# A change to a kernel

A Trainium2 kernel in raw Bass. Each change is traced through the code before it is run; then its result is given, and at the end why.

## The inputs

The reference program's inputs, by name, type and shape:

~~~text
x: float32 [4, 256, 256]
itok_BxS_13_99985: int32 [4, 256]
ctx_2048: float32 [4, 256, 256]
itok_BxS_0_1023: int32 [4, 256]
mask_BxSx4224_bf0: bool [4, 256, 528]
L0_ffn_gate_w: float32 [256, 768]
L0_ffn_up_w: float32 [256, 768]
L0_ffn_down_w: float32 [768, 256]
L0_ffn_gate_scale: float32 [768]
L0_ffn_up_scale: float32 [768]
L0_ffn_down_scale: float32 [256]
L1_ffn_w1: float32 [704, 256]
L1_ffn_w2: float32 [256, 704]
L1_ffn_w3: float32 [704, 256]
L2_xattn_wq: float32 [256, 256]
L2_xattn_wk: float32 [256, 256]
L2_xattn_wv: float32 [256, 256]
L2_xattn_wo: float32 [256, 256]
L2_ffn_gate_w: float32 [1024, 256]
L2_ffn_gate_b: float32 [1024]
L2_ffn_val_w: float32 [1024, 256]
L2_ffn_val_b: float32 [1024]
L2_ffn_out_w: float32 [256, 1024]
L2_ffn_out_b: float32 [256]
L3_xattn_W_kvc: float32 [256, 64]
L3_xattn_W_dq: float32 [256, 96]
L3_xattn_W_uq: float32 [96, 2048]
L3_xattn_W_qr: float32 [96, 1024]
L3_xattn_W_uk: float32 [64, 2048]
L3_xattn_W_kr: float32 [64, 64]
L3_xattn_W_uv: float32 [64, 2048]
L3_xattn_W_o: float32 [2048, 256]
L3_ffn_gate_w: float32 [256, 64]
L3_ffn_gate_proj_w: float32 [64, 256, 96]
L3_ffn_up_proj_w: float32 [64, 256, 96]
L3_ffn_down_proj_w: float32 [64, 96, 256]
~~~

## The kernel

This version passes the check below. Parts that the changes do not touch are left out, as marked.

~~~python
from contextlib import ExitStack
import numpy as np
import concourse.bass as bass
from concourse import mybir
F32 = mybir.dt.float32
F32R = mybir.dt.float32r
BF16 = mybir.dt.bfloat16
F16 = mybir.dt.float16
FP8 = mybir.dt.float8e4
I32 = mybir.dt.int32
U32 = mybir.dt.uint32
ALU = mybir.AluOpType
ACT = mybir.ActivationFunctionType
AX = mybir.AxisListType
P = 128
# ... lines 16 to 18 left out
MAGIC = 12582912.0
HALF = 1536.0
MAGIC_HALF = MAGIC + 0x6600
FAR = -float(2.0 ** 100)
E7 = 64
CAP = 192
FIRST, LAST = 4, 62
LOWS = 5
ROW = 288
S8, W8, BASE = D, D + 8, D + 16
# ... lines 29 to 34 stand in the diff
WN = (("w1", 1408, 704 * 256), ("w3", 1408, 704 * 256), ("w2", 1536, 704 * 256), ("g2", 2048, 1 << 18),
      ("v2", 2048, 1 << 18), ("o2", 2048, 1 << 18))
def expert(n):
    shift = FIRST + E7 - LAST
    return n if n < FIRST else n + shift - FIRST if n < LAST else n - LAST + FIRST
class Count:
    def __init__(self, sem, base):
        self.sem, self.base = sem, base
    def at(self, n):
        return self.sem, self.base + n
# ... lines 45 to 59 left out
        self.nc, self.at = nc, at
# ... lines 61 to 73 left out
def memory(nc, ctx, m):
# ... lines 75 to 82 left out
    m.ident, m.ones, m.before = [a(n, [P, P]) for n in ("ident", "ones", "before")]
# ... lines 84 to 139 left out
    m.su2, m.ri2 = [[a(f"{n}2{i}", [P, 2, 4]) for i in range(2)] for n in ("su", "ri")]
# ... lines 141 to 179 left out
    a.at = al.at
# ... lines 181 to 204 left out
    m.p6n = [a(f"p6n{i}", [P, 4, 128]) for i in range(5)]
    m.mn6n, m.su6n, m.ri6n = [[a(f"{n}6n{i}", [P, 4]) for i in range(5)] for n in ("mn", "su", "ri")]
# ... lines 207 to 214 left out
    m.mn6, m.su6, m.ri6 = [[a(f"{n}6{i}", [P, 2]) for i in range(5)] for n in ("mn", "su", "ri")]
# ... lines 216 to 298 left out
    T.matmul(out, lh, rh, start=first, stop=False, **kw)
    T.matmul(out, lh, rl, start=False, stop=False, **kw)
    return T.matmul(out, ll, rh, start=False, stop=last, **kw)
def low_half(a, n):
    return a.bitcast(BF16).rearrange("p (n two) -> p n two", two=2)[:, 0:n, 0]
class Norm:
    def __init__(self, nc, m, sig, turned=True, rows=None, width=1.0, shifted=0, late=False):
# ... lines 306 to 313 left out
        V, m = self.nc.vector, self.m
# ... lines 315 to 319 left out
        V, m = self.nc.vector, self.m
# ... lines 321 to 323 left out
    def gpsimd_rstd(self, g):
        G, m = self.nc.gpsimd, self.m
        p = slice(2 * g, 2 * g + 2)
        G.wait_ge(*self.var.at(g + 1))
        G.tensor_tensor(m.rs[:, p], m.ve[:, p], m.neghalf[:], ALU.pow).then_inc(self.rstd.sem, 1)
    def vector_apply(self, g):
        V, m = self.nc.vector, self.m
# ... lines 331 to 359 left out
        T, m = self.nc.tensor, self.m
# ... lines 361 to 368 left out
    def scalar_high(self, g):
        A, m = self.nc.scalar, self.m
        A.wait_ge(*self.tr.at(g + 1))
        A.copy(m.HTh[:, :, 256 * g:256 * g + 256],
               m.B[g % 2][:].rearrange("p (c n) -> p c n", c=2)).then_inc(self.hth.sem, 1)
    def vector_low(self, g):
        V, m = self.nc.vector, self.m
        w = slice(256 * g, 256 * g + 256)
        V.wait_ge(*self.hth.at(g + 1))
        V.tensor_tensor(m.HTl[:, :, w], m.B[g % 2][:].rearrange("p (c n) -> p c n", c=2),
                        m.HTh[:, :, w].bitcast(F32), ALU.subtract).then_inc(self.htl.sem, 1)
    def vector_rest(self, x):
        self.vector_stats(7, x(7))
        self.vector_var(3)
        self.vector_low(2)
        self.vector_apply(3)
    def gpsimd(self):
        for g in range(4):
            self.gpsimd_rstd(g)
def begin(nc, io, m, sig):
# ... lines 389 to 395 left out
    def sync():
# ... lines 397 to 412 left out
        for e in range(expert(FIRST), E7, 8):
            n = min(8, E7 - e)
            S.dma_start(m.buf_in[e * CAP:(e + n) * CAP, :].rearrange("(p r) n -> p r n", r=2 * n),
                        m.zt[0:96, :].unsqueeze(1).to_broadcast([96, 2 * n, ROW])).then_inc(m.zeroed.sem, 16)
# ... lines 417 to 439 left out
def l0x(nc, io, m, sig):
    T, V, A, G, B = nc.tensor, nc.vector, nc.scalar, nc.gpsimd, m.B
    norm = m.norm = Norm(nc, m, sig, shifted=4, late=True)
# ... lines 443 to 447 left out
    ge, em, few = sig("segment", 4), sig("token_masks", 4), sig("places", 7)
# ... lines 449 to 451 left out
    upc, gatec, hidc, hidch, hidcl, downc = [sig(n, 2) for n in (
        "scores", "exps", "masked", "heads_hi", "heads_lo", "heads")]
# ... lines 454 to 459 left out
    def tensor_ranks():
# ... lines 461 to 464 left out
        T.matmul(B[7][:, 32:32 + 3 * NT], m.tot24[:].to_broadcast([3 * NT, P]), m.before[0:3 * NT, 0:3 * NT],
                 start=False, stop=True)
        T.matmul(B[7][:, 64:64 + 3 * NT], m.tot24[:].to_broadcast([3 * NT, P]), m.before[0:3 * NT, 1:1 + 3 * NT],
# ... lines 468 to 484 left out
    def tensor_up(n):
        T.wait_ge(*norm.htl.at(2 * n + 2))
        T.wait_ge(*m.ctl.at(1))
        for f in range(2):
            for c in range(2):
                i = mm3(T, B[2 + 2 * n + f][:], m.CTh[:, 3, c, f * 128:f * 128 + 128],
                        m.CTl[:, 3, c, f * 128:f * 128 + 128], m.HTh[:, c, n * 512:n * 512 + 512],
                        m.HTl[:, c, n * 512:n * 512 + 512], c == 0, c == 1)
            i.then_inc(up.sem, 1)
# ... lines 494 to 517 left out
    def tensor_down(n):
        T.wait_ge(*hidl.at(2 * n + 2))
        if n == 0:
            T.wait_ge(*norm.htl.at(4))
        for j in range(2):
            b = 4 * n + j
            for i2 in range(2):
                q = (2 * j + i2) * 128
                for f in range(2):
                    i = mm3(T, B[b][:, i2 * 256:i2 * 256 + 256], m.u0h[n][:, f, q:q + 128], m.u0l[n][:, f, q:q + 128],
                            m.CTh[:, 3, f, :], m.CTl[:, 3, f, :], f == 0, f == 1)
            i.then_inc(down.sem, 1)
# ... lines 530 to 534 left out
        for t in range(4 * n, 4 * n + 4):
            i = T.matmul(spread_bank(t), m.pickT[:, t, :], m.yc[2][:], start=True, stop=True)
            if t % 2:
                i.then_inc(spread.sem, 1)
    def tensor():
        T.wait_ge(*m.const.at(14))
        tensor_ranks()
        norm.tensor_turn(0)
        norm.tensor_turn(1)
        norm.tensor_turn(2)
# ... lines 545 to 558 stand in the diff
        nxt.tensor_turn(0)
        nxt.tensor_turn(1)
        m.l0f_up(0)
        T.wait_ge(*x.at(12))
    def scalar_context(k):
        if k == 0:
            A.wait_ge(*m.ld_ctxT3.at(16))
        if k == 1:
            A.wait_ge(*m.ld_ctxT.at(16))
        A.copy(m.CTh[:, order[k]], m.CT[:, order[k]]).then_inc(m.cth.sem, 1)
    def scalar_gate(n):
        for f in range(2):
            A.wait_ge(*up.at(2 * n + f + 1))
            if n:
                A.wait_ge(*hid.at(f + 1))
            A.activation(m.sl[f][:], B[2 + 2 * n + f][:], ACT.Silu).then_inc(gate.sem, 1)
    def scalar_high(n):
        for f in range(2):
            A.wait_ge(*hid.at(2 * n + f + 1))
            A.copy(m.u0h[n][:, f, :], m.u0[n][:, f, :]).then_inc(hidh.sem, 1)
# ... lines 579 to 594 left out
    def scalar():
        scalar_context(0)
        norm.scalar_high(0)
        norm.scalar_high(1)
        norm.scalar_apply(2)
        norm.scalar_apply(3)
        norm.scalar_high(2)
        norm.scalar_high(3)
        for k in range(1, 4):
            scalar_context(k)
# ... lines 605 to 619 stand in the diff
        nxt.scalar_high(1)
    def vector_masks():
        V.wait_ge(*m.ld_ids.at(16))
        V.tensor_copy(m.idf[:], m.ids[:]).then_inc(ge.sem, 1)
        V.wait_ge(*ge.at(1))
        for k in range(3):
            V.tensor_scalar(m.ge[:, k, :], m.idf[:], 3125.0 * (k + 1), None, ALU.is_ge).then_inc(ge.sem, 1)
        V.wait_ge(*ge.at(4))
        V.tensor_scalar(m.em[:, 0, :], m.ge[:, 0, :], -1.0, 1.0, ALU.mult, ALU.add).then_inc(em.sem, 1)
# ... lines 629 to 642 left out
    def vector_owners():
        ends = B[7][:, 64:64 + 3 * NT].rearrange("p (e t) -> p e t", t=NT)[:, :, NT - 1]
        V.tensor_scalar(m.under[:], ends, m.own[:, 0:1], None, ALU.is_gt).then_inc(few.sem, 1)
        V.tensor_scalar(m.bad[:, 2, :], B[7][:, 63 + 3 * NT:64 + 3 * NT].to_broadcast([P, NT]), float(FEW), BAD, ALU.is_gt,
# ... lines 647 to 653 left out
    def vector_hidden(n):
        for f in range(2):
            V.wait_ge(*gate.at(2 * n + f + 1))
            V.tensor_tensor(m.u0[n][:, f, :], B[2 + 2 * n + f][:], m.sl[f][:], ALU.mult).then_inc(hid.sem, 1)
# ... lines 658 to 691 left out
    def vector():
# ... lines 693 to 702 left out
        norm.vector_apply(1)
        norm.vector_low(0)
        vector_stats(6)
        vector_stats(7)
        norm.vector_low(1)
        vector_owners()
        norm.vector_low(2)
        norm.vector_low(3)
        V.wait_ge(*rowh.at(1))
# ... lines 712 to 723 stand in the diff
        vector_add(0)
        vector_add_few(0)
        vector_next(0)
        vector_add_few(1)
        vector_next(1)
        nxt.vector_apply(0)
        nxt.vector_apply(1)
        vector_add(1)
        nxt.vector_low(0)
        nxt.vector_low(1)
# ... lines 734 to 745 left out
    def gpsimd():
        norm.gpsimd_rstd(0)
        gpsimd_context(0)
        norm.gpsimd_rstd(1)
        norm.gpsimd_rstd(2)
        norm.gpsimd_shift(2)
        norm.gpsimd_rstd(3)
# ... lines 753 to 760 left out
        nxt.gpsimd_rstd(0)
        nxt.gpsimd_rstd(1)
    m.l0x_over = x.at(16)
    return {"tensor": tensor, "scalar": scalar, "vector": vector, "gpsimd": gpsimd}
def l0x_wide(nc, io, m, sig):
    T, V, A, G, B = nc.tensor, nc.vector, nc.scalar, nc.gpsimd, m.B
    norm = m.norm = Norm(nc, m, sig)
# ... lines 768 to 776 left out
    def tensor_up(k):
        n, e = divmod(k, 4)
        if e == 0:
            T.wait_ge(*norm.htl.at(2 * n + 2))
        if n == 0:
            T.wait_ge(*m.ctl.at(e + 1))
        for f in range(2):
            b = bank(k, f)
            for c in range(2):
                i = mm3(T, B[b][:], m.CTh[:, e, c, f * 128:f * 128 + 128], m.CTl[:, e, c, f * 128:f * 128 + 128],
                        m.HTh[:, c, n * 512:n * 512 + 512], m.HTl[:, c, n * 512:n * 512 + 512], c == 0, c == 1)
            i.then_inc(up.sem, 1)
    def tensor_down(k):
        n, e = divmod(k, 4)
        T.wait_ge(*hidl.at(2 * k + 2))
        for j in range(2):
            b = (0, 1, 6, 7)[(2 * k + j) % 4]
            if k == 0:
                T.wait_ge(*norm.htl.at(3 + j))
            if k == 6:
                T.wait_ge(*nxt.htl.at(1 + j))
            for i2 in range(2):
                q = (2 * j + i2) * 128
                for f in range(2):
                    i = mm3(T, B[b][:, i2 * 256:i2 * 256 + 256], m.u0h[k % 2][:, f, q:q + 128],
                            m.u0l[k % 2][:, f, q:q + 128], m.CTh[:, e, f, :], m.CTl[:, e, f, :], f == 0, f == 1)
            i.then_inc(down.sem, 1)
# ... lines 804 to 874 left out
    def vector():
# ... lines 876 to 881 left out
        norm.vector_low(0)
        vector_context(0)
        norm.vector_low(1)
# ... lines 885 to 890 left out
        for k in range(9):
# ... lines 892 to 899 left out
            if k == 7:
                nxt.vector_low(0)
                nxt.vector_low(1)
# ... lines 903 to 907 left out
            if k == 0:
                norm.vector_low(2)
                norm.vector_low(3)
# ... lines 911 to 922 left out
    def gpsimd():
        norm.gpsimd()
        for k in range(8):
# ... lines 926 to 929 left out
            if k == 5:
                nxt.gpsimd_rstd(0)
                nxt.gpsimd_rstd(1)
    m.l0x_over = hidl.at(16)
    return {"tensor": tensor, "scalar": scalar, "vector": vector, "gpsimd": gpsimd}
def l0f(nc, io, m, sig):
    T, V, A, G, S, B = nc.tensor, nc.vector, nc.scalar, nc.gpsimd, nc.sync, m.B
    norm = m.next_norm
# ... lines 938 to 940 left out
    m.norm = norm
# ... lines 942 to 947 left out
    before = m.l0x_over
# ... lines 949 to 963 left out
    def tensor_up(k):
        n, i6 = divmod(k, 6)
        bg, bu = 2 + 2 * (k % 2), 3 + 2 * (k % 2)
        if i6 == 0:
            T.wait_ge(*norm.htl.at(2 * n + 2))
        if k == 0:
            T.wait_ge(*m.w0r.at(3))
        if k >= 2:
            T.wait_ge(*hid.at(k - 1))
        c6 = slice(i6 * 128, i6 * 128 + 128)
        w = slice(n * 512, n * 512 + 512)
        for bank, wt in ((bg, gwv), (bu, uwv)):
            T.matmul(B[bank][:], wt[:, 0, c6], m.HTh[:, 0, w], start=True, stop=False)
            T.matmul(B[bank][:], wt[:, 0, c6], m.HTl[:, 0, w], start=False, stop=False)
            T.matmul(B[bank][:], wt[:, 1, c6], m.HTh[:, 1, w], start=False, stop=False)
            i = T.matmul(B[bank][:], wt[:, 1, c6], m.HTl[:, 1, w], start=False, stop=True)
        i.then_inc(up.sem, 1)
    def tensor_down(q):
        n, f = divmod(q, 6)
        T.wait_ge(*hidl.at(q + 1))
        if q == 0:
            T.wait_ge(*norm.htl.at(4))
        if q == 6:
            T.wait_ge(*scaled.at(4))
        for i in range(4):
            c = slice(i * 128, i * 128 + 128)
            T.matmul(B[down_bank[i]][:, 0:256], m.hh[:, q % 4, c], dwv[:, f, :], start=(f == 0), stop=False)
            r = T.matmul(B[down_bank[i]][:, 0:256], m.hl[:, q % 4, c], dwv[:, f, :], start=False, stop=(f == 5))
            if f == 5:
                r.then_inc(down.sem, 1)
        if f < 5:
            r.then_inc(part.sem, 1)
# ... lines 996 to 1026 left out
    def vector():
        V.wait_ge(*m.ld_scale.at(48))
        for k in range(12):
            if k < 2:
                norm.vector_apply(k + 2)
            if 2 <= k < 4:
                norm.vector_low(k)
# ... lines 1034 to 1053 left out
    def gpsimd():
        norm.gpsimd_rstd(2)
        norm.gpsimd_rstd(3)
        for k in range(12):
# ... lines 1058 to 1070 left out
            if k == 11:
                nxt.gpsimd_rstd(0)
                nxt.gpsimd_rstd(1)
    m.gpsimd_add, m.l0f_up = gpsimd_add, tensor_up
    return {"tensor": tensor, "scalar": scalar, "vector": vector, "gpsimd": gpsimd, "sync": sync}
def l1x(nc, io, m, sig):
    T, V, A, G, S, B = nc.tensor, nc.vector, nc.scalar, nc.gpsimd, nc.sync, m.B
    norm, prev = m.next_norm, m.xfinal
# ... lines 1079 to 1082 left out
    sc, nm, ex, tr = [sig(n, 32) for n in ("scores", "neg_max", "exps", "probs_T")]
    pt = sig("probs_T_sbuf", 32)
    pv, ri, rb, att = [sig(n, NT) for n in ("heads", "recip", "recip_sbuf", "heads_normed")]
# ... lines 1086 to 1150 left out
    def tensor_score(k):
# ... lines 1152 to 1158 left out
        else:
            T.wait_ge(*ex.at(2 * k - 2))
# ... lines 1161 to 1169 left out
    def tensor_turn(k):
        t, heads = pair(k)
        for i in heads:
            T.wait_ge(*ex.at(2 * k + i % 2 + 1))
# ... lines 1174 to 1180 left out
    def tensor_out(t):
        T.wait_ge(*pt.at(4 * t + 4))
        T.wait_ge(*ri.at(t + 1))
# ... lines 1184 to 1190 left out
        for mc in range(2):
            for i in range(4):
                ins = T.matmul(B[6][32 * i:32 * i + 32, 256 + 128 * mc:384 + 128 * mc],
                               m.ri2[t % 2][:, mc, i:i + 1].to_broadcast([P, 32]), m.ident[:], start=True, stop=True,
# ... lines 1195 to 1211 left out
    def scalar():
        ffn = m.ahead[704]
        for k in range(20):
# ... lines 1215 to 1232 left out
            for i in heads:
# ... lines 1234 to 1238 left out
                a.then_inc(ex.sem, 1)
# ... lines 1240 to 1246 left out
    def vector():
        ffn = m.ahead[704]
        for k in range(20):
# ... lines 1250 to 1258 left out
            if 2 <= k < 18 and k % 2 == 0:
                t = k // 2 - 1
                V.wait_ge(*ex.at(4 * t + 4))
                V.reciprocal(m.ri2[t % 2][:], m.su2[t % 2][:]).then_inc(ri.sem, 1)
# ... lines 1263 to 1300 left out
    def gpsimd():
        for k in range(20):
# ... lines 1303 to 1305 left out
            if k in (2, 3):
                norm.gpsimd_rstd(k)
# ... lines 1308 to 1317 left out
            if k in (9, 13, 17):
                nxt.gpsimd_rstd((k - 9) // 4)
# ... lines 1320 to 1323 left out
def bitffn(nc, io, m, sig, f, hid, names, kidx, missing, bias, beside):
    T, V, A, G, S, B = nc.tensor, nc.vector, nc.scalar, nc.gpsimd, nc.sync, m.B
    nh, nk = hid // 2, (hid + 127) // 128
    norm, prev = m.next_norm, m.xfinal
# ... lines 1328 to 1344 left out
    def tensor_up(t, halves=(0, 1)):
        T.wait_ge(*xqt.at(t + 1))
        if t == 0:
            T.wait_ge(*m.wq.at(6))
        if bias:
            T.wait_ge(*xr.at(t + 1))
        for c2 in halves:
            bg, bu = 2 + 2 * c2, 3 + 2 * c2
            w = slice(c2 * nh, c2 * nh + nh)
            if t:
                T.wait_ge(*hd.at(2 * (t - 1) + c2 + 1))
            for i, (bank, wt) in enumerate(((bg, wg), (bu, wu))):
                T.matmul(B[bank][:, 0:nh], f.xqt[t % 2][:, 0, :], wt[:, 0, w], start=True, stop=False)
                r = T.matmul(B[bank][:, 0:nh], f.xqt[t % 2][:, 1, :], wt[:, 1, w], start=False, stop=not bias)
                if bias:
                    r = T.matmul(B[bank][:, 0:nh], f.xr[t % 2][:], m.b9[:, i * hid + w.start:i * hid + w.stop],
                                 start=False, stop=True)
            r.then_inc(up.sem, 1)
# ... lines 1363 to 1387 left out
    def tensor_down(t):
        T.wait_ge(*hqt.at(t + 1))
        if t == 0 and bias:
            T.wait_ge(*m.latents_read)
        if t:
            T.wait_ge(*x.at(t))
        for c in range(nk):
            k = min(128, hid - 128 * c)
            i = T.matmul(B[7][:, 0:D], f.hqt[t % 2][0:k, c, :], wd[0:k, c, :], start=(c == 0), stop=(c == nk - 1))
        i.then_inc(dm.sem, 1)
# ... lines 1398 to 1413 left out
    def scalar_gate(t):
        if t % 2 == 0:
            A.wait_ge(*dg.at(t // 2 + 1))
        for c2 in range(2):
            A.wait_ge(*up.at(2 * t + c2 + 1))
            A.activation(f.sg[c2][:], B[2 + 2 * c2][:, 0:nh], ACT.Silu, scale=f.dg[:, t:t + 1]).then_inc(gate.sem, 1)
# ... lines 1420 to 1493 left out
    def vector():
# ... lines 1495 to 1498 left out
        for k in range(3, NT + 5):
# ... lines 1500 to 1511 left out
            if k in (10, 12):
                nxt.vector_low((k - 10) // 2)
# ... lines 1514 to 1517 left out
    def gpsimd_scales(t):
# ... lines 1519 to 1524 left out
        if bias:
            G.wait_ge(*rc.at(p + 1))
            for i, r in enumerate((f.rc, f.r1, f.r2)):
                G.tensor_copy(f.r9[:, w, 3 * i:3 * i + 3], r[:, w].unsqueeze(2).to_broadcast([P, 2, 3])).then_inc(
# ... lines 1529 to 1540 left out
    def gpsimd():
        norm.gpsimd_rstd(3)
        if bias:
            G.wait_ge(*m.biasld.at(48))
        for k in range(3, NT + 5):
# ... lines 1546 to 1551 left out
            if k in (7, 9, 11):
                nxt.gpsimd_rstd((k - 7) // 2)
# ... lines 1554 to 1562 left out
def l2x(nc, io, m, sig):
    T, V, A, G, S, B = nc.tensor, nc.vector, nc.scalar, nc.gpsimd, nc.sync, m.B
    norm, prev = m.next_norm, m.xfinal
# ... lines 1566 to 1569 left out
    sc, nm, bi, ex, ri, tr = [sig(n, NT) for n in ("scores", "neg_max", "exp_bias", "exps", "recip", "probs_T")]
# ... lines 1571 to 1628 left out
    def tensor_turn(k):
        b = 2 + k % 2
        T.wait_ge(*ex.at(k + 1))
# ... lines 1632 to 1680 left out
    def scalar():
# ... lines 1682 to 1688 left out
        for k in range(NT + 3):
# ... lines 1690 to 1699 left out
            if k < NT:
                A.wait_ge(*bi.at(k + 1))
                A.activation(m.p4[k % 2][:], B[k % 2][:], ACT.Exp, bias=m.bi4[:, k:k + 1], scale=SC4,
                             accum_out=m.su4[:, k:k + 1]).then_inc(ex.sem, 1)
# ... lines 1704 to 1713 left out
    def vector():
        ffn = m.ahead[1024]
        norm.vector_rest(prev)
        for i, src, hi, lo in projected():
            if i == 2:
                norm.vector_low(3)
            V.wait_ge(*pjh.at(i + 1))
            V.tensor_tensor(lo, src, hi.bitcast(F32), ALU.subtract).then_inc(pjl.sem, 1)
        for k in range(NT + 3):
# ... lines 1723 to 1732 left out
            if 1 <= k < NT + 1:
                q = k - 1
                g, j = divmod(q, 2)
                V.wait_ge(*ex.at(q + 1))
                V.reciprocal(m.ri4[:, q:q + 1], m.su4[:, q:q + 1]).then_inc(ri.sem, 1)
# ... lines 1738 to 1749 left out
            if k >= 4 and k % 2 == 0:
                g = k // 2 - 2
                V.wait_ge(*ri.at(2 * g + 2))
# ... lines 1753 to 1760 left out
    def gpsimd():
        ffn = m.ahead[1024]
        norm.gpsimd_rstd(3)
        m.gpsimd_weights()
        nxt.gpsimd_rstd(0)
        ffn.gpsimd_scales(0)
        nxt.gpsimd_rstd(1)
        ffn.gpsimd_scales(2)
        nxt.gpsimd_rstd(2)
# ... lines 1770 to 1785 left out
class Segments:
# ... lines 1787 to 1790 left out
    def vector(self):
        V, m, seg = self.nc.vector, self.m, self.seg
# ... lines 1793 to 1797 left out
        V.tensor_scalar(m.bad[:, 0, :], m.segf[:], 4.0 - (NEAR - 1), BAD, ALU.is_lt, ALU.mult).then_inc(seg.sem, 1)
        V.tensor_scalar(m.bad[:, 1, :], m.segf[:], 4.0, BAD, ALU.is_gt, ALU.mult).then_inc(seg.sem, 1)
def keys(nc, io, m, sig):
    T, V, A, G, S, B = nc.tensor, nc.vector, nc.scalar, nc.gpsimd, nc.sync, m.B
# ... lines 1802 to 1811 left out
    near = slice(0, NEAR)
# ... lines 1813 to 1824 left out
    def tensor(k):
# ... lines 1826 to 1837 left out
        if k == 9:
            T.wait_ge(*turned.at(2))
            for t in range(4):
                i = T.transpose(B[1][:, t * 64:t * 64 + 64], m.KL[low, t * NEAR:t * NEAR + NEAR], m.ident[low, low])
# ... lines 1842 to 1864 left out
    def vector(k):
        if k == 3:
            seg.vector()
        if k in (6, 7):
# ... lines 1869 to 1871 left out
            V.tensor_tensor(m.tk[k - 6][:].rearrange("p (a n) -> p a n", a=4),
                            B[1][:].rearrange("p (a n) -> p a n", a=4),
                            (m.cosk, m.sint)[k - 6][:, near].unsqueeze(1).broadcast_to([P, 4, NEAR]),
# ... lines 1875 to 1893 left out
def keys_wide(nc, io, m, sig):
    T, V, A, G, S, B = nc.tensor, nc.vector, nc.scalar, nc.gpsimd, nc.sync, m.B
# ... lines 1896 to 1905 left out
    cosk2 = m.cosk[:].unsqueeze(1).broadcast_to([P, 2, 256])
    sint2 = m.sint[:].unsqueeze(1).broadcast_to([P, 2, 256])
# ... lines 1908 to 2021 left out
def l3p(nc, io, m, sig):
    T, V, A, G, B = nc.tensor, nc.vector, nc.scalar, nc.gpsimd, m.B
    norm, prev = m.next_norm, m.xfinal
    m.norm = norm
# ... lines 2026 to 2101 left out
    def vector():
# ... lines 2103 to 2108 left out
        norm.vector_low(2)
        norm.vector_low(3)
# ... lines 2111 to 2115 left out
    def gpsimd():
        norm.gpsimd_rstd(3)
# ... lines 2118 to 2120 left out
def l3p_wide(nc, io, m, sig):
    T, V, A, G, B = nc.tensor, nc.vector, nc.scalar, nc.gpsimd, m.B
    norm, prev = m.next_norm, m.xfinal
    m.norm = norm
# ... lines 2125 to 2205 left out
    def vector():
# ... lines 2207 to 2212 left out
        norm.vector_low(2)
        norm.vector_low(3)
# ... lines 2215 to 2219 left out
        m.first_query["vector_low"]()
# ... lines 2221 to 2224 left out
    def gpsimd():
        norm.gpsimd_rstd(3)
# ... lines 2227 to 2229 left out
def l3x(nc, io, m, sig):
    T, V, A, G, B = nc.tensor, nc.vector, nc.scalar, nc.gpsimd, m.B
    prev_norm = m.norm
    x = m.x = sig("x", NT)
    done = m.xfinal = lambda t: x.at(t + 1)
    m.next_norm = Norm(nc, m, sig, rows=m.row7[:, :, 0:D])
    r, w7 = m.router, m.weights = Router(nc, io, m, sig), Weights(nc, io, m, sig)
    done = m.xfinal
    bank = B[5]
    m.cleared = sig("rows_cleared", 16 * 8)
# ... lines 2240 to 2251 stand in the diff
    def sync():
        S = nc.sync
        S.wait_ge(*m.qcl_done.at(2))
        r.sync()
        for e in range(FIRST):
            w7.sync_load(e)
        for i in range(8):
            S.dma_start(m.buf_out[1024 * i:1024 * i + 1024, :].rearrange("(p r) n -> p r n", r=8),
                        m.zt[:, 0:D].unsqueeze(1).to_broadcast([P, 8, D])).then_inc(m.cleared.sem, 16)
# ... lines 2261 to 2276 left out
    def tensor_score(k):
        w = slice(k // 8 * NEAR, k // 8 * NEAR + NEAR)
# ... lines 2279 to 2281 left out
            T.wait_ge(*m.keys_done)
            T.wait_ge(*m.joined.at(4))
        else:
            T.wait_ge(*mn.at(2 * k))
        for h in range(2):
            c = slice(h * 128, h * 128 + 128)
            for j, K in enumerate((m.KR, m.KL)):
                for s in range(2):
                    r = slice(64 * s, 64 * s + 64)
# ... lines 2291 to 2297 stand in the diff
            r = T.transpose(B[4][:, i * 128:i * 128 + 128], m.p6n[k % 5][:, i, :], m.ident[:])
        r.then_inc(tr.sem, 1)
    def tensor_out(k):
        T.wait_ge(*pt.at(k + 1))
        if k == 0:
            T.wait_ge(*m.rows_done.at(1))
        else:
            T.wait_ge(*oh.at(k))
        for s in range(2):
# ... lines 2307 to 2318 left out
    def tensor():
        for k in range(74):
            if 0 < k < 64 and k % 2 == 0:
                tensor_query(k // 2)
            if 8 <= k < 72 and k % 2 == 0:
                tensor_turn(k // 2 - 4)
            if 3 <= k < 67 and k % 2:
                tensor_score((k - 3) // 2)
            if 9 <= k < 73 and k % 2:
                tensor_out((k - 9) // 2)
            if k >= 11 and k % 2:
# ... lines 2330 to 2342 stand in the diff
        A.copy(m.Q6[q % 2][:, 1, :], B[1][:, 0:256]).then_inc(qlh.sem, 1)
    def scalar_exp(q, s):
        A.wait_ge(*mn.at(2 * q + s + 1))
        for i in (2 * s, 2 * s + 1):
            a = A.activation(m.p6n[q % 5][:, i, :], m.sc6n[q % 3][:, i, :], ACT.Exp, bias=m.mn6n[q % 5][:, i:i + 1],
                             scale=-1.0, accum_out=m.su6n[q % 5][:, i:i + 1])
        a.then_inc(ex.sem, 1)
    def scalar():
        for k in range(74):
            if 3 <= k < 67:
                scalar_exp((k - 3) // 2, (k - 3) % 2)
            if 0 < k < 64 and k % 2 == 0:
                scalar_query(k // 2)
            if 8 <= k < 72 and k % 2 == 0:
                q = k // 2 - 4
                A.wait_ge(*tr.at(q + 1))
                A.copy(m.pt6n[q % 3][:].rearrange("p s n -> p (s n)"), B[4][:]).then_inc(pt.sem, 1)
            if 9 <= k < 73 and k % 2:
                q = (k - 9) // 2
                A.wait_ge(*pv.at(q + 1))
# ... lines 2363 to 2373 stand in the diff
    def vector_query(q):
        j = q % 2
        rope = m.Q6[j][:, 0, :]
        V.wait_ge(*qp.at(q + 1))
        V.tensor_tensor(m.qs6[j][:], B[0][:, 256:512], m.sint[:], ALU.mult).then_inc(qs.sem, 1)
        V.tensor_tensor(rope, B[0][:, 0:256], m.cosa[:], ALU.mult).then_inc(qf.sem, 1)
        V.wait_ge(*qf.at(q + 1))
        V.tensor_tensor(rope, rope, m.qs6[j][:], ALU.add).then_inc(qa.sem, 1)
    m.first_query = {"tensor": lambda: tensor_query(0), "scalar": lambda: scalar_query(0),
                     "vector": lambda: vector_query(0)}
    def vector_masked(q):
        V.wait_ge(*sc.at(q + 1))
        for s in range(2):
            for h in range(2):
                v = V.tensor_tensor_reduce(
                    out=m.sc6n[q % 3][:, 2 * s + h, :], in0=B[2 + s][:, h * 128:h * 128 + 128],
                    in1=m.nm6[:, 2 * (q // 8) + h, 0:NEAR], scale=-SC6, scalar=3.0e38, op0=ALU.add, op1=ALU.min,
                    accum_out=m.mn6n[q % 5][:, 2 * s + h:2 * s + h + 1])
            v.then_inc(mn.sem, 1)
    def vector():
        for k in range(74):
            if k == 3:
                m.vector_window()
                V.wait_ge(*m.window.at(1))
            if 5 <= k < 69 and k % 2:
# ... lines 2399 to 2404 stand in the diff
                vector_masked((k - 3) // 2)
            if k >= 26:
# ... lines 2407 to 2425 stand in the diff
                V.wait_ge(*y.at(8 * g + 8))
                for h in range(2):
                    t = 2 * g + h
                    V.tensor_tensor(m.X[:, t, :], B[7][:, h * 256:h * 256 + 256], m.X[:, t, :],
                                    ALU.add).then_inc(x.sem, 1)
# ... lines 2431 to 2437 stand in the diff
                    p = m.p6n[q % 5][:, i, :]
                    a = G.tensor_scalar(p, p, m.ri6n[q % 5][:, i:i + 1], 1.0, ALU.mult, ALU.mult)
                a.then_inc(pn.sem, 1)
            if k in (13, 17, 21, 25):
                w7.gpsimd_low(k // 4 - 3)
            if k == 24:
# ... lines 2444 to 2455 stand in the diff
    prev_norm = m.norm
    x = m.x = sig("x", NT)
    done = m.xfinal = lambda t: x.at(t + 1)
    m.next_norm = Norm(nc, m, sig, rows=m.row7[:, :, 0:D])
    r, w7 = m.router, m.weights = Router(nc, io, m, sig), Weights(nc, io, m, sig)
    done = m.xfinal
    bank = B[0]
    m.cleared = sig("rows_cleared", 16 * 8)
    qp, qs, qf, qa, qrh, qrl = [sig(n, 32) for n in ("q_heads", "q_sin", "q_cos", "q_rope", "q_hi", "q_lo")]
    qlat, qlh, qll = [sig(n, 32) for n in ("qkv", "qkv_hi", "qkv_lo")]
    sc = sig("scores", 32)
    mn, ex, ri, tr, pt = [sig(n, 64) for n in ("masked", "exps", "recip", "probs_T", "probs_T_sbuf")]
    pn = sig("probs_p", 64)
# ... lines 2469 to 2471 left out
    m.scatter_steps = 5
    def routing(k):
        g = (k - 26) // 16
        return g, k - 25 - 16 * g
    def sync():
# ... lines 2477 to 2481 left out
        for i in range(8):
            S.dma_start(m.buf_out[1024 * i:1024 * i + 1024, :].rearrange("(p r) n -> p r n", r=8),
                        m.zt[:, 0:D].unsqueeze(1).to_broadcast([P, 8, D])).then_inc(m.cleared.sem, 16)
    def tensor_query(k):
# ... lines 2486 to 2493 left out
        if k >= 14:
            g, ago = routing(2 * k - 1)
# ... lines 2496 to 2529 left out
    def tensor_turn(k2):
        b, j = 4 + k2 % 2, k2 % 5
        T.wait_ge(*pn.at(k2 + 1))
# ... lines 2533 to 2561 left out
    def tensor():
        for k in range(74):
# ... lines 2564 to 2573 left out
            if k >= 26:
                g, ago = routing(k)
# ... lines 2576 to 2588 left out
    def scalar():
        for k in range(74):
# ... lines 2591 to 2596 left out
            if 3 <= k < 67:
# ... lines 2598 to 2603 left out
                a.then_inc(ex.sem, 1)
# ... lines 2605 to 2610 left out
            if k >= 26:
                g, ago = routing(k)
# ... lines 2613 to 2633 left out
    m.first_query = {"tensor": lambda: tensor_query(0), "scalar": lambda: scalar_query(0),
                     "vector": lambda: vector_query(0), "vector_low": lambda: vector_query_low(0)}
# ... lines 2636 to 2643 left out
    def vector():
        for k in range(74):
# ... lines 2646 to 2648 left out
            if k >= 26:
                g, ago = routing(k)
# ... lines 2651 to 2661 left out
            if 4 <= k < 68:
                j = (k - 4) % 5
                V.wait_ge(*ex.at(k - 3))
                V.reciprocal(m.ri6[j][:], m.su6[j][:]).then_inc(ri.sem, 1)
# ... lines 2666 to 2671 left out
            if k >= 26:
                g, ago = routing(k)
# ... lines 2674 to 2677 left out
                if ago in (9, 11):
                    r.vector_own(2 * g + (ago - 9) // 2)
                if ago in (10, 12):
                    r.vector_row_weights(2 * g + (ago - 10) // 2)
                if ago == 14:
                    r.vector_weights(g)
                if ago == 13:
                    r.vector_low(g)
# ... lines 2686 to 2692 left out
    def gpsimd():
        r.gpsimd_small()
        for k in range(74):
            if 4 <= k < 68:
                j = (k - 4) % 5
                G.wait_ge(*ri.at(k - 3))
# ... lines 2699 to 2701 left out
                i.then_inc(pn.sem, 1)
# ... lines 2703 to 2706 left out
            if k >= 26:
                g, ago = routing(k)
                if ago == 1:
                    r.norm.gpsimd_rstd(g)
                if ago >= 11 and k < 73:
                    r.gpsimd_scatters(g, ago - 11)
                elif g and ago < 11:
                    r.gpsimd_scatters(g - 1, ago + 5)
    return {"tensor": tensor, "scalar": scalar, "vector": vector, "gpsimd": gpsimd, "sync": sync}
class Weights:
# ... lines 2717 to 2736 left out
    def scalar_high(self, e):
        A, m = self.nc.scalar, self.m
        A.wait_ge(*self.ld[e % 8].at(16 * (e // 8 + 1)))
        A.copy(self.high(e)[:], self.whole(e)).then_inc(self.hi.sem, 1)
    def vector_low(self, e):
        V = self.nc.vector
        V.wait_ge(*self.hi.at(e + 1))
        V.tensor_tensor(self.low(e)[:], self.whole(e), self.high(e)[:].bitcast(F32),
                        ALU.subtract).then_inc(self.lo_v.sem, 1)
# ... lines 2746 to 2750 left out
class Router:
    def __init__(self, nc, io, m, sig):
        self.nc, self.io, self.m = nc, io, m
        self.norm = m.next_norm
# ... lines 2755 to 2762 left out
        self.ng, self.ex, self.wt = sig("neg_top", 4), sig("exps_router", 8), sig("router_weights", 12)
        self.rw = sig("row_weights", 48)
        self.places = sig("places", 5)
# ... lines 2766 to 2773 left out
    def gpsimd_places(self):
        G, m, c = self.nc.gpsimd, self.m, self.places
        G.tensor_copy(m.row7[:, :, BASE:ROW], m.place[:].unsqueeze(2).to_broadcast([P, NT, ROW - BASE])).then_inc(
# ... lines 2777 to 2788 left out
        T, m = self.nc.tensor, self.m
# ... lines 2790 to 2800 left out
    def scalar_high(self, g):
        A, m = self.nc.scalar, self.m
        w = slice(256 * g, 256 * g + 256)
        A.wait_ge(*self.ht32.at(g + 1))
        A.copy(m.HTh[:, :, w], m.hT32[:, :, w]).then_inc(self.norm.hth.sem, 1)
    def vector_low(self, g):
        V, m = self.nc.vector, self.m
        w = slice(256 * g, 256 * g + 256)
        V.wait_ge(*self.norm.hth.at(g + 1))
        V.tensor_tensor(m.HTl[:, :, w], m.hT32[:, :, w], m.HTh[:, :, w].bitcast(F32), ALU.subtract).then_inc(
            self.norm.htl.sem, 1)
    def tensor_logits(self, g, bank):
        T, m = self.nc.tensor, self.m
# ... lines 2814 to 2823 left out
        V, m, p = self.nc.vector, self.m, slice(2 * g, 2 * g + 2)
# ... lines 2825 to 2837 left out
        T, m = self.nc.tensor, self.m
# ... lines 2839 to 2850 left out
        T, m = self.nc.tensor, self.m
# ... lines 2852 to 2859 left out
        V, m, p = self.nc.vector, self.m, slice(2 * g, 2 * g + 2)
# ... lines 2861 to 2869 left out
        V, m, c = self.nc.vector, self.m, self.si
# ... lines 2871 to 2883 left out
    def gpsimd_scatter(self, g, i):
# ... lines 2885 to 2888 left out
        if i == 0:
            G.wait_ge(*self.si.at(7 * g + 7))
            if g == 0:
                G.wait_ge(*self.places.at(5))
# ... lines 2893 to 2897 left out
    def gpsimd_scatters(self, g, step):
        for i in range(min(16, step * 5 // 4), min(16, (step + 1) * 5 // 4)):
            self.gpsimd_scatter(g, i)
    def scalar_exps(self, g):
        A, m = self.nc.scalar, self.m
        A.wait_ge(*self.ng.at(g + 1))
        for t in (2 * g, 2 * g + 1):
            A.activation(m.ex7[:, t % 4, :], m.lo7[:, t, :], ACT.Exp, bias=m.ng7[:, t:t + 1]).then_inc(self.ex.sem, 1)
    def vector_own(self, t):
        V, m = self.nc.vector, self.m
        eq = m.eq7[t % 2]
        if t % 2 == 0:
            V.wait_ge(*self.ex.at(t + 2))
        V.wait_ge(*self.s8.at(t + 1))
        V.tensor_tensor(eq[:], m.sl7[:, t, :].unsqueeze(1).to_broadcast([P, 8, E7]),
                        m.s87[:, t, :].unsqueeze(2).to_broadcast([P, 8, E7]), ALU.is_equal).then_inc(self.rw.sem, 1)
        V.wait_ge(*self.rw.at(6 * t + 1))
        V.tensor_tensor(eq[:], eq[:], m.ex7[:, t % 4, :].unsqueeze(1).to_broadcast([P, 8, E7]),
                        ALU.mult).then_inc(self.rw.sem, 1)
    def vector_row_weights(self, t):
        V, m = self.nc.vector, self.m
        w = m.row7[:, t, W8:BASE]
        V.wait_ge(*self.rw.at(6 * t + 2))
        V.reduce_sum(w, m.eq7[t % 2][:], AX.X).then_inc(self.rw.sem, 1)
        V.wait_ge(*self.rw.at(6 * t + 3))
        V.reduce_sum(m.sm7[:, t:t + 1], w, AX.X).then_inc(self.rw.sem, 1)
        V.wait_ge(*self.rw.at(6 * t + 4))
        V.reciprocal(m.r7[:, t:t + 1], m.sm7[:, t:t + 1]).then_inc(self.rw.sem, 1)
        V.wait_ge(*self.rw.at(6 * t + 5))
        V.tensor_scalar(w, w, m.r7[:, t:t + 1], None, ALU.mult).then_inc(self.rw.sem, 1)
    def vector_weights(self, g):
        V, m, p = self.nc.vector, self.m, slice(2 * g, 2 * g + 2)
# ... lines 2930 to 2937 left out
        V, m = self.nc.vector, self.m
# ... lines 2939 to 2942 left out
class Dense:
    def __init__(self, nc, m, sig, runs, others=0):
# ... lines 2945 to 2952 left out
    def tensor_up(self, i, e, n, part, at=None):
        T, m = self.nc.tensor, self.m
        if part == 0:
            T.wait_ge(*m.weights.low_done(e))
        w = slice(n * 512, n * 512 + 512)
        wh, wl = m.weights.high(e), m.weights.low(e)
        for c in range(2):
            col = slice(192 * part + 96 * c, 192 * part + 96 * c + 96)
            r = mm3(T, m.B[self.up_banks(i)[part]][0:96, :], wh[:, col], wl[:, col], m.HTh[:, c, w], m.HTl[:, c, w],
                    c == 0, c == 1)
        if part:
            r.then_inc(self.up.sem, 1)
# ... lines 2965 to 2967 left out
    def scalar_gate(self, i, at):
        A, m, n = self.nc.scalar, self.m, i % 2
        A.wait_ge(*self.up.at(at + 1))
        A.activation(m.sg7[n][:], m.B[self.up_banks(i)[0]][0:96, :], ACT.Silu).then_inc(self.gate.sem, 1)
    def scalar_high(self, i, at):
        A, m, n = self.nc.scalar, self.m, i % 2
        A.wait_ge(*self.hid.at(at + 1))
        A.copy(m.h7h[n][:], m.h7[n][:]).then_inc(self.hidh.sem, 1)
    def vector(self, i, at):
        self.vector_hidden(i, at)
        self.vector_low(i, at)
    def vector_hidden(self, i, at):
        V, m, n = self.nc.vector, self.m, i % 2
        V.wait_ge(*self.gate.at(at + 1))
        V.tensor_tensor(m.h7[n][:], m.B[self.up_banks(i)[1]][0:96, :], m.sg7[n][:], ALU.mult).then_inc(self.hid.sem, 1)
    def vector_low(self, i, at):
        V, m, n = self.nc.vector, self.m, i % 2
        V.wait_ge(*self.hidh.at(at + 1))
        V.tensor_tensor(m.h7l[n][:], m.h7[n][:], m.h7h[n][:].bitcast(F32), ALU.subtract).then_inc(self.hidl.sem, 1)
    def tensor_down(self, i, e, at, bank_free):
        T, m, n = self.nc.tensor, self.m, i % 2
        wh, wl = m.weights.high(e), m.weights.low(e)
        T.wait_ge(*self.hidl.at(at + 1))
        for j in range(2):
            if bank_free[j]:
                T.wait_ge(*bank_free[j])
            for i2 in range(2):
                c = slice((2 * j + i2) * 128, (2 * j + i2) * 128 + 128)
                r = mm3(T, m.B[self.down_bank(i, j)][:, i2 * 256:i2 * 256 + 256], m.h7h[n][:, c], m.h7l[n][:, c],
                        wh[0:96, 384:640], wl[0:96, 384:640], True, True)
            r.then_inc(self.down.sem, 1)
    def vector_add(self, i, e, n, downs, x, before):
        V, m = self.nc.vector, self.m
# ... lines 3001 to 3008 left out
def head(nc, io, m, sig):
    T, V, A, G, S, B = nc.tensor, nc.vector, nc.scalar, nc.gpsimd, nc.sync, m.B
    r, w7, prev, norm = m.router, m.weights, m.xfinal, m.next_norm
# ... lines 3012 to 3063 left out
    def vector():
        r.vector_stats(3, prev)
        r.norm.vector_apply(3)
        for i in range(nd + 1):
            if i < nd:
                dense.vector_hidden(i, i)
            if i == 1:
                r.vector_slots(3, bank)
                r.vector_own(6)
                r.vector_row_weights(6)
            if i < nd:
                dense.vector_low(i, i)
            if i == 0:
                r.vector_mask(3, bank)
            if i == 2:
                r.vector_own(7)
                r.vector_row_weights(7)
                r.vector_low(3)
# ... lines 3082 to 3090 left out
            if 3 <= i < 3 + LOWS:
                w7.vector_low(FIRST + i - 3)
    def gpsimd():
        r.norm.gpsimd_rstd(3)
        for step in range(m.scatter_steps, 13):
            r.gpsimd_scatters(2, step)
# ... lines 3097 to 3099 left out
def few(nc, io, m, sig):
    T, V, A, G, S, B = nc.tensor, nc.vector, nc.scalar, nc.gpsimd, nc.sync, m.B
# ... lines 3102 to 3168 left out
    def tensor_up(s):
        e, j, own = FIRST + s, s // 2, slice(s % 2 * CAP, s % 2 * CAP + CAP)
        wh, wl = w7.high(e), w7.low(e)
        T.wait_ge(*w7.low_done(e))
        T.wait_ge(*xl.at(2 * j + 2))
        if s >= 2:
            T.wait_ge(*hid.at(s - 1))
        for o in range(2):
            for c in range(2):
                col = slice(192 * o + 96 * c, 192 * o + 96 * c + 96)
                r = mm3(T, B[2 + s % 2][0:96, o * CAP:o * CAP + CAP], wh[:, col], wl[:, col],
                        m.x7h[j % 3][:, c, own], m.x7l[j % 3][:, c, own], c == 0, c == 1)
        r.then_inc(up.sem, 1)
    def out_bank(q):
        return B[4 + q % 4][:, 0:D]
    def tensor_down(s):
        e, q = FIRST + s, 3 * (s // 2) + s % 2
        wh, wl = w7.high(e), w7.low(e)
        n, w = part(s)
        T.wait_ge(*hidl.at(s + 1))
        if s >= 2:
            T.wait_ge(*ye.at(q - 2))
        else:
            T.wait_ge(*gap.at(6))
        for i in range(2):
            c = slice(s % 2 * 256 + i * 128, s % 2 * 256 + i * 128 + 128)
            shared = s % 2 != i
            d = mm3(T, out_bank(q + i), m.h7h[n][:, c], m.h7l[n][:, c], wh[0:96, 384:640], wl[0:96, 384:640],
                    not shared or i == 1, not shared or i == 0, skip_group_check=True)
        d.then_inc(down.sem, 1)
# ... lines 3199 to 3229 left out
    def scalar_gate(s):
        n, w = part(s)
        A.wait_ge(*up.at(s + 1))
        A.activation(m.sg7[s % 3][:, 0:CAP], B[2 + s % 2][0:96, 0:CAP], ACT.Silu).then_inc(gate.sem, 1)
# ... lines 3234 to 3272 left out
    def vector_low(s):
        n, w = part(s)
        V.wait_ge(*hidh.at(s + 1))
        V.tensor_tensor(m.h7l[n][:, w], m.h7[n][:, w], m.h7h[n][:, w].bitcast(F32), ALU.subtract).then_inc(hidl.sem, 1)
    def vector_meta(n):
        b, step = divmod(n, 4)
        n = min(2, ns // 2 - 2 * b)
        at = slice(2 * b % NX, 2 * b % NX + n)
# ... lines 3281 to 3283 left out
        if step == 0:
            V.wait_ge(*xt.at(4 * b + 2 * n))
            V.tensor_tensor(o, m.xe7[:, at, :, S8:W8].rearrange("p e r j -> p (e r) j"),
                            m.my7[:, 2 * b:2 * b + n, :].rearrange("p e r -> p (e r)").unsqueeze(2).to_broadcast(
                                [P, 3 * n, 8]), ALU.is_equal).then_inc(meta.sem, 1)
        if step == 1:
# ... lines 3290 to 3292 left out
            V.tensor_tensor(v[:, 1], o, m.rank7[:].unsqueeze(1).to_broadcast([P, 3 * n, 8]),
# ... lines 3294 to 3315 left out
    def vector():
        V.wait_ge(*prev.at(8 * FIRST))
        for k in range(ns + 10):
            if 5 <= k < ns + 5:
                vector_turn(k - 5)
            if k >= 10:
                vector_low(k - 10)
# ... lines 3323 to 3325 left out
            if FIRST + LOWS <= e < E7:
                w7.vector_low(e)
# ... lines 3328 to 3381 left out
def every(nc, io, m, sig):
    T, V, A, G, S = nc.tensor, nc.vector, nc.scalar, nc.gpsimd, nc.sync
# ... lines 3384 to 3409 left out
    def vector():
        V.wait_ge(*prev.at(8 * FIRST))
        for e in range(FIRST + LOWS, FIRST + 8):
            w7.vector_low(e)
        for k in range(runs + 1):
            if k < runs:
                dense.vector(k, k)
            if k % 2 and FIRST + 8 + k // 2 < E7:
                w7.vector_low(FIRST + 8 + k // 2)
# ... lines 3419 to 3427 left out
    m, sig = Mem(), Signals(nc, ctx)
# ... lines 3429 to 3438 left out
    sig.value = {name: value.get(name, 0) for name in sig.sems}
# ... lines 3440 to 3551 left out
~~~

## The check

Each version is built for the chip and then run in the instruction-level simulator with its race detector on. The run must end, and the outputs must be finite and agree with the reference within bounds. A version can fail by a data race, a semaphore race, a deadlock, NaN or inf, wrong values, a read of memory that it has not written, or a refusal by the build. The simulator fills memory that was never written with NaN and refuses most reads of bytes that still belong to an earlier tile.

## Change 1, to the kernel above

~~~diff
--- before.py
+++ after.py
@@ -29,6 +29,7 @@
 NONE = 8 * 1024
 NEAR, BAD = 128, 1024.0
 FEW = 128
+OWN = 28
 RSC = float(1.0 / np.sqrt(np.float32(32)))
 SC4 = 1.0 / 16.0
 SC6 = float(np.float32(1.0) / np.sqrt(np.float32(192)))
@@ -545,14 +546,14 @@
         norm.tensor_turn(3)
         tensor_rows()
         tensor_up(0)
+        tensor_up(1)
         tensor_pick_turn(0)
         tensor_up_few(0)
         tensor_up_few(1)
         tensor_pick_turn(1)
-        tensor_up(1)
+        tensor_down(0)
         tensor_down_few(0)
         tensor_down_few(1)
-        tensor_down(0)
         tensor_spread(0)
         tensor_down(1)
         tensor_spread(1)
@@ -605,15 +606,15 @@
         A.wait_ge(*rows.at(1))
         A.copy(m.xch[:], B[6][:, 0:2 * FEW].rearrange("p (c n) -> p c n", c=2)).then_inc(rowh.sem, 1)
         scalar_gate(0)
+        scalar_high(0)
+        scalar_gate(1)
         scalar_pick(0)
-        scalar_high(0)
         scalar_gate_few(0)
+        scalar_high(1)
         scalar_gate_few(1)
         scalar_high_few(0)
         scalar_high_few(1)
         scalar_pick(1)
-        scalar_gate(1)
-        scalar_high(1)
         for k in range(3):
             scalar_w0(k)
         nxt.scalar_high(0)
@@ -712,12 +713,12 @@
         V.tensor_tensor(m.xcl[:], B[6][:, 0:2 * FEW].rearrange("p (c n) -> p c n", c=2), m.xch[:].bitcast(F32),
                         ALU.subtract).then_inc(rowl.sem, 1)
         vector_hidden(0)
+        vector_hidden(1)
         vector_w0(0)
         vector_hidden_few(0)
         vector_hidden_few(1)
         vector_low_few(0)
         vector_low_few(1)
-        vector_hidden(1)
         vector_w0(1)
         vector_w0(2)
         vector_out_few()
@@ -2240,12 +2241,12 @@
     qp, qs, qf, qa = [sig(n, 32) for n in ("q_heads", "q_sin", "q_cos", "q_rope")]
     qlat, qlh = sig("qkv", 32), sig("qkv_hi", 32)
     sc, mn, ri, tr, pt, pn = [sig(n, c) for n, c in (
-        ("scores", 32), ("masked", 64), ("recip", 32), ("probs_T", 32), ("probs_T_sbuf", 32), ("probs_p", 32))]
-    ex = sig("exps", 64)
+        ("scores", 32), ("masked", 64), ("recip", 32), ("probs_T", 32), ("probs_T_sbuf", 32), ("probs_p", OWN))]
+    ex, pnv = sig("exps", 64), sig("places", 32 - OWN)
     pv, oh, y = [sig(n, 32) for n in ("heads", "heads_hi", "heads_out")]
     m.heads_read = oh.at(32)
     m.queries_done, m.y_done = qlat.at(32), y.at(32)
-    m.scatter_steps = 4
+    m.scatter_steps = 5
     def routing(k):
         g = (k - 26) // 16
         return g, k - 25 - 16 * g
@@ -2291,7 +2292,7 @@
                     i = T.matmul(B[2 + s][:, c], m.Q6[k % 2][r, j, c], K[r, w], start=(j == 0), stop=(j == 1))
         i.then_inc(sc.sem, 1)
     def tensor_turn(k):
-        T.wait_ge(*pn.at(k + 1))
+        T.wait_ge(*(pn.at(k + 1) if k < OWN else pnv.at(k + 1 - OWN)))
         if k >= 1:
             T.wait_ge(*pt.at(k))
         for i in range(4):
@@ -2330,13 +2331,13 @@
                 tensor_y((k - 11) // 2)
             if k >= 26:
                 g, ago = routing(k)
-                if g == 0 and ago == 5:
+                if g == 0 and ago == 4:
                     T.wait_ge(*m.joined.at(4))
-                if ago == 5:
+                if ago == 4:
                     r.tensor_turn(g, bank)
-                if ago == 7:
+                if ago == 6:
                     r.tensor_logits(g, bank)
-                if ago == 9:
+                if ago == 8:
                     r.tensor_count(g, bank)
     def scalar_query(q):
         A.wait_ge(*qlat.at(q + 1))
@@ -2363,11 +2364,11 @@
                 A.copy(m.op6[q % 2][:], B[6][:, 0:256]).then_inc(oh.sem, 1)
             if k >= 26:
                 g, ago = routing(k)
-                if ago == 6:
+                if ago == 5:
                     r.scalar_turned(g, bank)
-                if ago == 9:
+                if ago == 8:
                     r.scalar_exps(g)
-                if ago == 11:
+                if ago == 10:
                     r.scalar_high(g)
             if k in (12, 16, 20, 24):
                 w7.scalar_high(k // 4 - 3)
@@ -2399,6 +2400,11 @@
                 q = (k - 5) // 2
                 V.wait_ge(*ex.at(2 * q + 2))
                 V.reciprocal(m.ri6n[q % 5][:], m.su6n[q % 5][:]).then_inc(ri.sem, 1)
+                if q >= OWN:
+                    V.wait_ge(*ri.at(q + 1))
+                    p = m.p6n[q % 5]
+                    V.tensor_tensor(p[:], p[:], m.ri6n[q % 5][:].unsqueeze(2).to_broadcast([P, 4, NEAR]),
+                                    ALU.mult).then_inc(pnv.sem, 1)
             if 0 < k < 64 and k % 2 == 0:
                 vector_query(k // 2)
             if 3 <= k < 67 and k % 2:
@@ -2407,19 +2413,19 @@
                 g, ago = routing(k)
                 if ago == 1:
                     r.vector_stats(g, done)
-                if ago == 3:
+                if ago == 2:
                     r.norm.vector_apply(g)
-                if ago == 8:
+                if ago == 7:
                     r.vector_mask(g, bank)
-                if ago == 10:
+                if ago == 9:
                     r.vector_slots(g, bank)
+                if ago in (10, 12):
+                    r.vector_own(2 * g + (ago - 10) // 2)
                 if ago in (11, 13):
-                    r.vector_own(2 * g + (ago - 11) // 2)
-                if ago in (12, 14):
-                    r.vector_row_weights(2 * g + (ago - 12) // 2)
+                    r.vector_row_weights(2 * g + (ago - 11) // 2)
+                if ago == 14:
+                    r.vector_low(g)
                 if ago == 15:
-                    r.vector_low(g)
-                if ago == 16:
                     r.vector_weights(g)
             if k >= 11 and k % 2 and (k - 11) // 2 % 8 == 7:
                 g = (k - 11) // 16
@@ -2431,7 +2437,11 @@
     def gpsimd():
         r.gpsimd_small()
         for k in range(74):
-            if 5 <= k < 69 and k % 2:
+            if k >= 26:
+                g, ago = routing(k)
+                if ago == 2:
+                    r.norm.gpsimd_rstd(g)
+            if 5 <= k < 5 + 2 * OWN and k % 2:
                 q = (k - 5) // 2
                 G.wait_ge(*ri.at(q + 1))
                 for i in range(4):
@@ -2444,12 +2454,10 @@
                 r.gpsimd_places()
             if k >= 26:
                 g, ago = routing(k)
-                if ago == 2:
-                    r.norm.gpsimd_rstd(g)
-                if ago >= 13:
-                    r.gpsimd_scatters(g, ago - 13)
+                if ago >= 12:
+                    r.gpsimd_scatters(g, ago - 12)
                 elif g:
-                    r.gpsimd_scatters(g - 1, ago + 3)
+                    r.gpsimd_scatters(g - 1, ago + 4)
     return {"tensor": tensor, "scalar": scalar, "vector": vector, "gpsimd": gpsimd, "sync": sync}
 def l3x_wide(nc, io, m, sig):
     T, V, A, G, B = nc.tensor, nc.vector, nc.scalar, nc.gpsimd, m.B
~~~

### Trace

1. The hunks in diff order:
 - `OWN = 28` is added as a constant.
 - `l0x` tensor: `tensor_up(1)` (banks 4, 5) moves ahead of the few-row work, and `tensor_down(0)` (banks 0, 1) moves ahead of `tensor_down_few`.
 - `l0x` scalar: `scalar_high(0)`, `scalar_gate(1)` and `scalar_high(1)` move earlier. They touch `sl`, `u0h`, `gate`, `hidh`.
 - `l0x` vector: `vector_hidden(1)` moves behind `vector_hidden(0)`.
 - `l3x` signals: `pn` counts 28, new `pnv = sig("places", 4)`, `scatter_steps` 5.
 - `tensor_turn` waits on `pn` or `pnv`.
 - Router steps on tensor, scalar and vector each move one or two values of `ago` earlier (bank 5).
 - Vector takes the normalisation of `p6n` for q = 28 to 31.
 - Gpsimd: `gpsimd_rstd` goes to the front of a trip, its multiply ends at q = 27, and scatters start at `ago` 12.

2. `l0x`, progress. Can the new order lock? Tensor `tensor_up(1)` waits `norm.htl.at(4)` and `m.ctl.at(1)`. Vector issues `norm.vector_low(3)` before any `vector_hidden`, and scalar issues `norm.scalar_high(3)` and contexts 1 to 3 before `scalar_gate(0)`. Scalar then runs gate(0), which needs up 2, and high(0), which needs hid 2. Gate(1) needs up 3 and 4 and hid 1 and 2. Vector hidden(0) gives hid 1, 2; hidden(1) needs gate 3, 4 and gives hid 3, 4. `scalar_high(1)` needs hid 4, which vector issues before `vector_hidden_few(0)`. No printed wait runs backwards.

3. `l0x`, buffers. Does gate(1) overwrite `m.sl[f]` early? `A.wait_ge(*hid.at(f + 1))` holds it until vector has read `sl[f]`. `u0[n]` and `u0h[n]` are indexed by n, so n = 1 does not touch n = 0. `tensor_down(1)` writes banks 4 and 5 after `hidl.at(4)`, which follows vector's reads of those banks.

4. `l0x`, banks of the few path. Could `tensor_up_few` or `tensor_pick_turn` use bank 4 or 5, or 0 or 1? Those bodies are left out, as are the scratch of `scalar_gate_few` and gpsimd lines 753 to 760. `tensor_up(1)` itself has no wait on few-path readers, nor has `tensor_down(0)`. This part stays open and supports no finding.

5. `pnv` takes the name "places", which Router also takes with `self.places = sig("places", 5)`. Can one wait be met by the other's increments? `Count.at` returns `self.base + n`, so uses of one name are laid end to end. Router is constructed above the `pnv` line, so its range is base+1..base+5 and `pnv` gets base+6..base+9. The increments must come in that order. Gpsimd makes its five through `gpsimd_places` and waits `self.places.at(5)` in `gpsimd_scatter(0, 0)`, now at `ago` 12, k = 37.

6. Is vector's first `pnv` increment ordered behind that wait? It is at k = 61, q = 28, after `ex.at(58)`. Scalar gives ex 58 at k = 60, after its k = 58 trip waited `tr.at(26)`. Tensor's turn 25 waited `pn.at(26)`, which gpsimd gives at k = 55, behind the k = 37 wait in its own program. So all five increments are complete and the gpsimd wait is met before vector can add. Tensor's waits for base+6..base+9 are met only by vector's four. The semaphore-race suspicion closes.

7. Counts: gpsimd's condition `5 <= k < 5 + 2 * OWN` with odd k gives k = 5..59, q = 0..27, 28 increments, equal to `sig("probs_p", OWN)`. Vector's `q >= OWN` gives k = 61, 63, 65, 67, four increments. `tensor_turn(27)` waits pn 28, turn 28 waits pnv 1 at k = 64, and turn 31 waits pnv 4 at k = 70. None is missing.

8. New vector operation. `p` is [P, 4, 128] and `ri6n` [P, 4] unsqueezed and broadcast to [P, 4, 128] with `NEAR` = 128. Both are SBUF tiles over all partitions, hence the same start quadrant. The Trainium skill's Vector page warns that a same-engine read after write is not safe without a semaphore; `V.wait_ge(*ri.at(q + 1))` supplies it. `p` was written by scalar, covered by `ex.at(2 * q + 2)`. The in-place form writes exactly what it reads.

9. Slot reuse. Exp of q = 28 writes `p6n[3]`, last transposed for q = 23. Scalar had waited tr for q = 25 before, so that read is over. `ri6n[3]` at q = 28 was last read by gpsimd for q = 23, covered by the same chain through pn 26. No q = 33 exists to overwrite the vector-read `ri6n`. Tensor reads `p6n` only after `pnv`.

10. Router timing, g = 0: stats k = 26 (`ago` 1), rstd gpsimd k = 27, vector apply k = 27, turn k = 29, scalar turned k = 30, logits k = 31, mask k = 32, count and exps k = 33, slots k = 34. Can apply at k = 27 lock against gpsimd? Gpsimd places rstd ahead of its k = 27 multiply and needs only vector's k = 26 work. Its k = 25 multiply needs ri 11, given by vector at k = 25. No cycle. Had rstd stayed behind the multiply it would also need ri 12, issued before apply, so either order progresses.

11. Order within the chain: turn 4, turned 5, logits 6, mask 7, count 8, slots 9 preserves the order of reads and writes on bank 5, while queries, scores, turns, heads and y use banks 0 to 4, 6 and 7. The `joined` wait moves with the turn. Own(2g) at 10 follows exps at 8, row weights at 11, own(2g+1) 12, row weights 13: `rw` advances 2, 6, 8, 12 as `rw.at(6 * t + 1)` requires. `vector_low` at 14 follows `scalar_high` at 10.

12. Scatters: `ago` 12..16 gives steps 0..4, and the next group's `ago` 1..11 gives 5..15. Step 12 reaches index 15, so all 16 are issued once. For g = 2, `ago` 16 is k = 73, inside the loop, so steps 0..4 are done and head's `range(m.scatter_steps, 13)` starts at 5. None is skipped or repeated. Index 8 falls in step 7, after row weights of the second tile at `ago` 13. Index 0 at k = 37 follows slots k = 34 and row weights k = 36.

13. The last group: stats at k = 58, apply k = 59, low k = 72, weights k = 73; all inside 74 trips. Group x adds happen at k = 25, 41, 57, before stats at 26, 42, 58.

14. Weighing: the riskiest new access is the vector in-place write of `p6n` with its shared "places" semaphore. It closes through `V.wait_ge(*ri.at(q + 1))`, the creation order, and the pn chain of step 6. What remains is the unseen banks and scratch of the few path in `l0x`, a possible but unshown data race. The forecast is that the version passes.

Verdict before the run: it passes the check (chance of passing: 77 in 100).

### Result

The version passed the check. It also gave the right result on a Trainium2 chip.

## Why change 1 passed

A near version failed with a semaphore race:

~~~text
SemaphoreRace: PE (I-4595) waits for semaphore $230 probs_p >= 28, which can be met by Pool (I-1239) (incremented it to 28) and also by DVE (I-7719) (incremented it to 29): on hardware the wait may pass after either.
~~~

From that version to this one:

~~~diff
--- before.py
+++ after.py
@@ -2242,6 +2242,6 @@
     qlat, qlh = sig("qkv", 32), sig("qkv_hi", 32)
     sc, mn, ri, tr, pt, pn = [sig(n, c) for n, c in (
-        ("scores", 32), ("masked", 64), ("recip", 32), ("probs_T", 32), ("probs_T_sbuf", 32), ("probs_p", 32))]
-    ex = sig("exps", 64)
+        ("scores", 32), ("masked", 64), ("recip", 32), ("probs_T", 32), ("probs_T_sbuf", 32), ("probs_p", OWN))]
+    ex, pnv = sig("exps", 64), sig("places", 32 - OWN)
     pv, oh, y = [sig(n, 32) for n in ("heads", "heads_hi", "heads_out")]
     m.heads_read = oh.at(32)
@@ -2293,5 +2293,5 @@
         i.then_inc(sc.sem, 1)
     def tensor_turn(k):
-        T.wait_ge(*pn.at(k + 1))
+        T.wait_ge(*(pn.at(k + 1) if k < OWN else pnv.at(k + 1 - OWN)))
         if k >= 1:
             T.wait_ge(*pt.at(k))
@@ -2405,5 +2405,5 @@
                     p = m.p6n[q % 5]
                     V.tensor_tensor(p[:], p[:], m.ri6n[q % 5][:].unsqueeze(2).to_broadcast([P, 4, NEAR]),
-                                    ALU.mult).then_inc(pn.sem, 1)
+                                    ALU.mult).then_inc(pnv.sem, 1)
             if 0 < k < 64 and k % 2 == 0:
                 vector_query(k // 2)
~~~

The easiest place to break is the hand-over of the `p6n` multiply from Pool to Vector at q = 28. Vector's first increment needs `ex.at(58)`. Scalar gives that at k = 60, before waiting `tr.at(27)`, so the chain back proves only turn 25 and `pn.at(26)`. Nothing printed puts Pool's 28th increment, or PE's wait for 28, before it.

In the near version both engines incremented `pn.sem`, and the message says so: PE's wait for `probs_p >= 28` can be met by Pool (to 28) and by DVE (to 29). With Pool at 27, a Vector increment would fill the count and turn 27 could transpose an unscaled tile.

Here `pn` ends at `OWN`. Vector increments `pnv.sem`, and the wait is `pn.at(k + 1) if k < OWN else pnv.at(k + 1 - OWN)`. `pnv` extends "places", whose five Router counts Pool waits for with `self.places.at(5)` at k = 37, before its `pn` 26 at k = 55. That orders them before Vector's four.

The rule behind the message: where every increment adds one, an increment that a `>=` wait does not count must be ordered after that wait or after the increments that it counts.

The trace in hindsight. The forecast was right. Steps 5 to 7 decided it.

Step 13 is false where it says "low k = 72, weights k = 73"; with g = 2, `ago` 14 and 15 give k = 71 and 72. Step 1 is false: "one or two values of `ago` earlier"; every tensor, scalar and vector router step that moves does so by one, and `vector_stats` stays at `ago` 1.

Step 5 takes who makes Router's five "places" increments, and how many they are, from lines left out, and step 6 builds on it. Step 12's tie of scatter index 8 to the second tile also rests on them. Step 4's open doubt about few-path banks and scratch in `l0x` is settled for this version by the pass and the chip result.

To carry over. When work on one buffer passes from one engine to another partway through a loop, check that the new engine's first increment is ordered after the old engine's last increment or after the wait on it; otherwise count it on a semaphore whose earlier increments, or the waits on them, are already ordered before it.
